# A change to a kernel

A Trainium2 kernel in raw Bass for eight cores. Each change is traced through the code before it is run; then its result is given, and at the end why.

## The inputs

From the reference program:

~~~python
kernel_name = 'mk_seq_preln_d1_jaxref_4096_885dcf'
def setup_inputs(seed: int = 0):
    np.random.seed(seed)
    _w = jnp.asarray
    def _L0_attn_setup():
        import jax, jax.numpy as jnp
        import numpy as np
        HDC_DIM = 4096
        N_HEADS = 4
        HEAD_DIM = HDC_DIM // N_HEADS
        def _ste_sign(w):
            alpha = jnp.mean(jnp.abs(w), axis=-1, keepdims=True)
            hard = alpha * jnp.sign(w)
            hard = jnp.where(hard == 0, alpha, hard)
            return jax.lax.stop_gradient(hard - w) + w
        key = jax.random.key(seed)
        kx, kq, kk, kv = jax.random.split(key, 4)
        B, T = (4, 2048)
        x = jax.random.normal(kx, (B, T, HDC_DIM), dtype=jnp.float32)
        bv_q = jax.random.normal(kq, (N_HEADS, HEAD_DIM), dtype=jnp.float32) * 0.02
        bv_k = jax.random.normal(kk, (N_HEADS, HEAD_DIM), dtype=jnp.float32) * 0.02
        bv_v = jax.random.normal(kv, (N_HEADS, HEAD_DIM), dtype=jnp.float32) * 0.02
        return {'x': x, 'bv_q': bv_q, 'bv_k': bv_k, 'bv_v': bv_v}
    _L0_attn_in = _L0_attn_setup()
    def _L0_ffn_setup():
        import jax, jax.numpy as jnp
        import numpy as np
        LORA_RANK = 16
        LORA_ALPHA = 16
        LORA_SCALE = LORA_ALPHA / LORA_RANK
        key = jax.random.key(seed)
        k1, k2, k3, k4, k5 = jax.random.split(key, 5)
        B, S, D_IN, D_OUT, N_LORA, R = (8, 2048, 4096, 4096, 3, LORA_RANK)
        std = 1.0 / np.sqrt(D_IN)
        x = jax.random.normal(k1, (B, S, D_IN), dtype=jnp.float32)
        weight = jax.random.truncated_normal(k2, -3.0, 3.0, (D_OUT, D_IN), dtype=jnp.float32) * std
        bias = jax.random.normal(k3, (D_OUT,), dtype=jnp.float32) * 0.01
        lora_A = jax.random.normal(k4, (N_LORA, R, D_IN), dtype=jnp.float32) * std
        lora_B = jax.random.normal(k5, (N_LORA, D_OUT, R), dtype=jnp.float32) * 0.02
        lora_start_indices = jnp.arange(4, dtype=jnp.int64) * 2
        return {'x': x, 'weight': weight, 'bias': bias, 'lora_A': lora_A, 'lora_B': lora_B, 'lora_start_indices': lora_start_indices}
    _L0_ffn_in = _L0_ffn_setup()
    _d = {
        "L0_attn_x": _L0_attn_in["x"],
        "L0_attn_bv_q": _L0_attn_in["bv_q"],
        "L0_attn_bv_k": _L0_attn_in["bv_k"],
        "L0_attn_bv_v": _L0_attn_in["bv_v"],
        "L0_ffn_weight": _L0_ffn_in["weight"],
        "L0_ffn_bias": _L0_ffn_in["bias"],
        "L0_ffn_lora_A": _L0_ffn_in["lora_A"],
        "L0_ffn_lora_B": _L0_ffn_in["lora_B"],
        "L0_ffn_lora_start_indices": _L0_ffn_in["lora_start_indices"],
    }
    _x0 = _d["L0_attn_x"]
    _d["L0_attn_x"] = jax.random.normal(jax.random.fold_in(jax.random.key(seed), 1), (1, 16384, 4096), dtype=_x0.dtype)
    del _x0
    return _d
~~~

## The kernel

This version passes the check below. Parts that the changes do not touch are left out, as marked.

~~~python
import contextlib
import numpy as np
import ml_dtypes
import concourse.bass as bass
import concourse.mybir as mybir
from concourse.bass_utils import run_bass_kernel_spmd
F32 = mybir.dt.float32
BF16 = mybir.dt.bfloat16
I32 = mybir.dt.int32
OP = mybir.AluOpType
AF = mybir.ActivationFunctionType
AX = mybir.AxisListType.X
T, D, H, HD = 16384, 4096, 4, 1024
NCORE = 8
NKG = 16
NQ = T // NCORE
NDC = 8
EPS = 1e-5
SIG_SCALE = 0.125
R = 7
KW = 144
AW = 528
_PROG_CACHE = {}
VIS = [(h, kg) for h in range(H) for kg in range(NKG - 1, -1, -1)]
NV = len(VIS)
def chunks(kg):
    n = NKG - kg
    s = -(-n // 4)
    out, lo = [], kg
    for c in range(s):
        w = n // s + (1 if c < n % s else 0)
        out.append((lo, lo + w))
        lo += w
    return out
CHUNKS = [chunks(kg) for _, kg in VIS]
SB = [sum(len(c) for c in CHUNKS[:f]) for f in range(NV + 1)]
TKG = [(0, 3), (3, 6), (6, 8)]
NT0 = 8 * NKG
def events(f):
    tk = [("tk", t, g) for t in range(8) for g in range(3)] if f + 1 < NV else []
    if f < 0:
        return tk
    s = len(CHUNKS[f])
    main = []
    for c in range(s + 1):
        if c < s:
            main += [("qk", c, t) for t in range(8)]
        if c >= 1:
            main += [("av", c - 1, dc) for dc in range(NDC)]
    out, n = [], 0
    room = len(main) - 4
    for i, ev in enumerate(main):
        out.append(ev)
        while n < len(tk) and (n + 1) * room <= (i + 1) * len(tk):
            out.append(tk[n])
            n += 1
    return out
EVENTS = {f: events(f) for f in range(-1, NV)}
def ring_loads():
    order = []
    def keys(f):
        for t in range(8):
            if VIS[f][0] == 0:
                order.extend([("st", f, t, q) for q in (1, 2, 3)])
            order.append(("v", f, t, 0))
    keys(0)
    for f in range(NV):
        h, kg = VIS[f]
        if h:
            order.append(("fl", h - 1, kg, 0))
        if f + 1 < NV:
            keys(f + 1)
    order.extend([("fl", H - 1, j, 0) for j in range(NKG)])
    return order
RING = ring_loads()
RING_AT = {what: n for n, what in enumerate(RING)}
FLUSH = ([(h, kg) for h in range(H - 1) for kg in range(NKG - 1, -1, -1)]
         + [(H - 1, j) for j in range(NKG)])
FLUSH_AT = {what: n for n, what in enumerate(FLUSH)}
NFL = len(FLUSH)
def build_program():
    nc = bass.Bass("TRN2", target_bir_lowering=False, dynamic_dma_scratch_size=2048)
    xk_d = nc.dram_tensor("xk", [NKG, 8, H, 128, HD], F32, kind="ExternalInput").ap()
    xq_d = nc.dram_tensor("xq", [H, NKG, 128, NDC * 128], F32, kind="ExternalInput").ap()
    wT_d = nc.dram_tensor("wT", [32, 128, 32 * 128], F32, kind="ExternalInput").ap()
    bvT_d = nc.dram_tensor("bvT", [128, 96], F32, kind="ExternalInput").ap()
    bia_d = nc.dram_tensor("biaT", [128, 32], F32, kind="ExternalInput").ap()
    lA_d = nc.dram_tensor("lAT", [128, 3 * 512], F32, kind="ExternalInput").ap()
    lB_d = nc.dram_tensor("lBT", [128, 3 * 512], F32, kind="ExternalInput").ap()
    lsi_d = nc.dram_tensor("lsi", [1, 4], I32, kind="ExternalInput").ap()
    ids_d = nc.dram_tensor("ids", [128, KW], BF16, kind="ExternalInput").ap()
    m16_d = nc.dram_tensor("m16", [128, 128], BF16, kind="ExternalInput").ap()
    y_d = nc.dram_tensor("y", [32, 128, NQ], F32, kind="ExternalOutput").ap()
    x1_d = nc.dram_tensor("x1", [NKG, 128, H, HD], BF16, kind="Internal").ap()
    be_d = nc.dram_tensor("be", [16, D], BF16, kind="Internal").ap()
    with contextlib.ExitStack() as SH:
        def sem(name):
            return SH.enter_context(nc.semaphore(name))
        d_bv, d_cst, d_lo, d_lsi, d_be = (sem("d_bv"), sem("d_cst"), sem("d_lo"), sem("d_lsi"),
                                          sem("d_be"))
        g_cst, s_abs, v_abs, p_al, v_bind = (sem("g_cst"), sem("s_abs"), sem("v_abs"), sem("p_al"),
                                             sem("v_bind"))
        v_be, v_as, p_as, v_pro = sem("v_be"), sem("v_as"), sem("p_as"), sem("v_pro")
        v_own, g_own = sem("v_own"), sem("g_own")
        d_ring = [sem(f"d_ring{i}") for i in range(R)]
        v_bn, v_st, g_r, s_v = sem("v_bn"), sem("v_st"), sem("g_r"), sem("s_v")
        p_tk, s_tk, v_tk, v_qg = sem("p_tk"), sem("s_tk"), sem("v_tk"), sem("v_qg")
        p_qk, s_sig, v_msk, p_av, v_acc = (sem("p_qk"), sem("s_sig"), sem("v_msk"), sem("p_av"),
                                           sem("v_acc"))
        v_fl = sem("v_fl")
        d_x1 = [sem("d_x10"), sem("d_x11")]
        d_x = [sem(f"d_x{i}") for i in range(4)]
# ... lines 113 to 119 left out
        def sb(stack, name, shape, dt):
            return stack.enter_context(nc.sbuf_tensor(name, shape, dt))
        ids = sb(SH, "ids_s", [128, KW], BF16)
        m16 = sb(SH, "m16_s", [128, 128], BF16)
        ones_f = sb(SH, "ones_f", [128, 128], F32)
        ones_b = sb(SH, "ones_b", [128, 128], BF16)
        epsc = sb(SH, "epsc", [128, 1], F32)
        bvT = sb(SH, "bvT_s", [128, 96], F32)
        gv = sb(SH, "gv", [128, 64], F32)
        biaT = sb(SH, "biaT_s", [128, 32], F32)
        aeT = sb(SH, "aeT", [128, 512], BF16)
        nasum = sb(SH, "nasum", [16, 1], F32)
        rc = sb(SH, "rc", [128, NT0], F32)
        nmr = sb(SH, "nmr", [128, NT0], F32)
        with contextlib.ExitStack() as PR:
            lA = sb(PR, "lA", [128, 1536], F32)
            lB = sb(PR, "lB", [128, 1536], F32)
            aef = sb(PR, "aef", [128, 512], F32)
            bef = sb(PR, "bef", [128, 512], F32)
            beb = sb(PR, "beb", [128, 512], BF16)
            lsi = sb(PR, "lsi_s", [128, 4], I32)
            lsf = sb(PR, "lsf", [128, 8], F32)
            w3 = sb(PR, "w3", [128, 3], F32)
            absw = sb(PR, "absw", [128, 96], F32)
            sgn = sb(PR, "sgn", [128, 96], F32)
            asum = sb(PR, "asum", [128, 16], F32)
            al = sb(PR, "al", [128, 12], F32)
            pmisc = PR.enter_context(nc.psum_tensor("pmisc", [128, 512], F32))
        with contextlib.ExitStack() as AT:
            acc = sb(AT, "acc", [128, NDC * NQ], F32)
            QgT = sb(AT, "QgT", [128, NDC * NQ], BF16)
            KT = [sb(AT, f"KT{i}", [128, 64 * KW], BF16) for i in range(2)]
            V = [sb(AT, f"V{i}", [128, 8 * HD], BF16) for i in range(2)]
            attn = [sb(AT, f"attn{i}", [128, 8 * AW], BF16) for i in range(2)]
            ring = [sb(AT, f"ring{i}", [128, HD], F32) for i in range(R)]
            x1o = [sb(AT, f"x1o{i}", [128, HD], BF16) for i in range(2)]
            st6 = [sb(AT, f"st6{i}", [128, 48], F32) for i in range(2)]
            mv = [sb(AT, f"mv{i}", [128, 4], F32) for i in range(4)]
            gt = sb(AT, "gt", [128, 4], F32)
            pqk = [AT.enter_context(nc.psum_tensor(f"pqk{i}", [128, 512], F32)) for i in range(3)]
            pav = [AT.enter_context(nc.psum_tensor(f"pav{i}", [128, 512], F32)) for i in range(3)]
            ptk = [AT.enter_context(nc.psum_tensor(f"ptk{i}", [128, 512], F32)) for i in range(2)]
        acc3 = acc[:, :].rearrange("p (dc q) -> p dc q", dc=NDC)
        QgT3 = QgT[:, :].rearrange("p (dc q) -> p dc q", dc=NDC)
        with contextlib.ExitStack() as FF:
            x1T = sb(FF, "x1T", [128, NKG * D], BF16)
# ... lines 166 to 176 left out
            py = [FF.enter_context(nc.psum_tensor(f"py{i}", [128, 512], F32)) for i in range(5)]
            pws = FF.enter_context(nc.psum_tensor("pws", [128, 512], F32))
            pu = FF.enter_context(nc.psum_tensor("pu", [128, 512], F32))
            pss = FF.enter_context(nc.psum_tensor("pss", [128, 512], F32))
        x1T4 = x1T[:, :].rearrange("p (j dc i) -> p j dc i", j=NKG, dc=32)
        sqb = [yb[:, 1024 * i:1024 * (i + 1)].bitcast(BF16) for i in range(2)]
        aeo = wb[1]
        def tk_done(E, k):
            if k < 3 * NT0:
                E.wait_ge(s_tk, k + 1)
            else:
                E.wait_ge(v_tk, k + 1 - 3 * NT0)
        def wait_attention(E):
            E.wait_ge(p_av, 8 * SB[NV])
            E.wait_ge(s_sig, 8 * SB[NV])
            E.wait_ge(s_v, 8 * NV)
            E.wait_ge(v_acc, 8 * SB[NV])
            E.wait_ge(v_fl, NFL)
            E.wait_ge(d_x1[0], 16 * (NFL // 2))
            E.wait_ge(d_x1[1], 16 * (NFL // 2))
        def sync(E):
            E.dma_start(out=bvT[:], in_=bvT_d).then_inc(d_bv, 16)
            E.dma_start(out=ids[:], in_=ids_d).then_inc(d_cst, 16)
            E.dma_start(out=m16[:], in_=m16_d).then_inc(d_cst, 16)
            E.dma_start(out=biaT[:], in_=bia_d).then_inc(d_cst, 16)
            E.dma_start(out=lsi[:], in_=lsi_d.partition_broadcast(128)).then_inc(d_lsi, 16)
            E.dma_start(out=lA[:], in_=lA_d).then_inc(d_lo, 16)
            E.dma_start(out=lB[:], in_=lB_d).then_inc(d_lo, 16)
            E.wait_ge(v_pro, 1)
            for n, (kind, a, b, q) in enumerate(RING):
                if n >= R:
                    kind0, a0, b0, q0 = RING[n - R]
                    if kind0 == "st":
                        E.wait_ge(v_bn, 4 * (8 * a0 + b0) + q0)
                    elif kind0 == "v":
                        E.wait_ge(s_v, 8 * a0 + b0 + 1)
                    else:
                        E.wait_ge(v_fl, FLUSH_AT[a0, b0] + 1)
                if kind == "fl":
                    src = xq_d[a, b]
                else:
                    h, kg = VIS[a]
                    src = xk_d[kg, b, q if kind == "st" else h]
                E.dma_start(out=ring[n % R][:], in_=src).then_inc(d_ring[n % R], 16)
            wait_attention(E)
            E.dma_start(out=wst[0][:], in_=wT_d[0]).then_inc(d_w[0], 16)
            for j in range(NKG):
                E.dma_start(out=x1T[:, D * j:D * (j + 1)],
                            in_=x1_d[j].rearrange("p h c -> p (h c)")).then_inc(d_x[j // 4], 16)
                if j == 3:
                    E.wait_ge(d_be, 16)
                    E.dma_start(out=beT[:], in_=be_d).then_inc(d_bt, 16)
                    E.dma_start(out=wst[1][:], in_=wT_d[1]).then_inc(d_w[1], 16)
            for ot in range(2, 32):
# ... lines 231 to 234 left out
        def gpsimd(E):
            own = 0
            def then_next(instruction):
                nonlocal own
                own += 1
                instruction.then_inc(g_own, 1)
                E.wait_ge(g_own, own)
            E.memset(ones_f[:], 1.0).then_inc(g_cst, 1)
            E.memset(ones_b[:], 1.0).then_inc(g_cst, 1)
            E.memset(epsc[:], EPS).then_inc(g_cst, 1)
            E.wait_ge(v_be, 1)
            E.dma_start(out=be_d.rearrange("r (a c) -> (r a) c", c=512), in_=beb[:]).then_inc(
                d_be, 16)
            for n in range(NT0):
                kg, t = VIS[n // 8][1], n % 8
                col = 8 * kg + t
                mean, ve0, sh = mv[n % 4][:, 0:1], mv[n % 4][:, 2:3], mv[n % 4][:, 3:4]
                r0, q0 = gt[:, 1:2], gt[:, 2:3]
                E.wait_ge(v_st, n + 1)
                then_next(E.tensor_scalar(out=r0.bitcast(I32), in0=sh.bitcast(I32), scalar1=-1.0,
                                          scalar2=float(0x5F3759DF), op0=OP.mult, op1=OP.add))
                for step in range(3):
                    then_next(E.tensor_scalar(out=q0, in0=r0, scalar1=r0, scalar2=ve0,
                                              op0=OP.mult, op1=OP.mult))
                    then_next(E.tensor_scalar(out=q0, in0=q0, scalar1=-0.5, scalar2=1.5,
                                              op0=OP.mult, op1=OP.add))
                    dst = rc[:, col:col + 1] if step == 2 else r0
                    then_next(E.tensor_scalar(out=dst, in0=r0, scalar1=q0, scalar2=None,
                                              op0=OP.mult))
                E.tensor_scalar(out=nmr[:, col:col + 1], in0=mean, scalar1=rc[:, col:col + 1],
                                scalar2=-1.0, op0=OP.mult, op1=OP.mult).then_inc(g_r, 1)
            for n, (h, j) in enumerate(FLUSH):
                E.wait_ge(v_fl, n + 1)
                E.dma_start(out=x1_d[j, :, h, :], in_=x1o[n % 2][:]).then_inc(d_x1[n % 2], 16)
            wait_attention(E)
            E.memset(aeo[:], 1.0).then_inc(g_ae, 1)
# ... lines 271 to 278 left out
        def vector(E):
            own = 0
            def then_next(instruction):
                nonlocal own
                own += 1
                instruction.then_inc(v_own, 1)
                E.wait_ge(v_own, own)
            E.wait_ge(d_bv, 16)
            then_next(E.tensor_scalar(out=sgn[:], in0=bvT[:], scalar1=0.0, scalar2=2.0,
                                      op0=OP.is_ge, op1=OP.mult))
# ... lines 289 to 291 left out
            E.reduce_sum(al[:], absw[:, :].rearrange("p (n c) -> p n c", c=NDC),
                         axis=AX).then_inc(v_abs, 1)
            E.wait_ge(p_al, 1)
            then_next(E.tensor_scalar_mul(al[:], pmisc[:, 0:12], 1.0 / HD))
            for n in range(12):
                i = E.tensor_scalar_mul(bvT[:, 8 * n:8 * n + 8], sgn[:, 8 * n:8 * n + 8],
                                        al[:, n:n + 1])
            then_next(i)
            E.tensor_mul(gv[:, 0:32], bvT[:, 0:32], bvT[:, 32:64])
            E.tensor_copy(gv[:, 32:64], bvT[:, 64:96]).then_inc(v_bind, 1)
            E.wait_ge(d_lsi, 16)
            then_next(E.tensor_copy(lsf[:, 0:4], lsi[:]))
            then_next(E.tensor_single_scalar(lsf[:, 0:4], lsf[:, 0:4], 0.0, OP.is_le))
            then_next(E.reduce_sum(lsf[:, 4:5], lsf[:, 0:4], axis=AX))
            E.memset(w3[:, 0:1], 2.0)
            E.memset(w3[:, 1:2], 3.0)
            then_next(E.memset(w3[:, 2:3], 4.0))
            then_next(E.tensor_single_scalar(w3[:], w3[:], lsf[:, 4:5], OP.subtract))
            then_next(E.tensor_mul(w3[:], w3[:], w3[:]))
            then_next(E.tensor_scalar(out=w3[:], in0=w3[:], scalar1=-1.0, scalar2=1.0,
                                      op0=OP.mult, op1=OP.add))
            then_next(E.tensor_relu(w3[:], w3[:]))
            E.wait_ge(d_lo, 32)
            for src, dst, fin in ((lB, bef, beb), (lA, aef, aeT)):
                then_next(E.tensor_scalar_mul(dst[:], src[:, 0:512], w3[:, 0:1]))
                for i in (1, 2):
                    then_next(E.scalar_tensor_tensor(
                        out=dst[:], in0=src[:, 512 * i:512 * (i + 1)], scalar=w3[:, i:i + 1],
                        in1=dst[:], op0=OP.mult, op1=OP.add))
                if fin is beb:
                    E.tensor_copy(fin[:], dst[:]).then_inc(v_be, 1)
                else:
                    then_next(E.tensor_copy(fin[:], dst[:]))
            E.reduce_sum(asum[:], aeT[:, :].rearrange("p (dc r) -> p r dc", r=16),
                         axis=AX).then_inc(v_as, 1)
            E.wait_ge(p_as, 1)
            E.wait_ge(v_bind, 1)
            E.wait_ge(d_be, 16)
            E.wait_ge(d_cst, 48)
            E.wait_ge(g_cst, 3)
            E.tensor_scalar_mul(nasum[:], pmisc[0:16, 16:17], -1.0).then_inc(v_pro, 1)
            def stat(n):
                if n >= NT0:
                    return
                f, t = n // 8, n % 8
                for q in range(4):
                    what = ("st", f, t, q + 1) if q < 3 else ("v", f, t, 0)
                    m = RING_AT[what]
                    E.wait_ge(d_ring[m % R], 16 * (m // R + 1))
                    E.bn_stats(out=st6[n % 2][:, 12 * q:12 * q + 6], in_=ring[m % R][:, 0:512])
                    E.bn_stats(out=st6[n % 2][:, 12 * q + 6:12 * q + 12],
                               in_=ring[m % R][:, 512:1024]).then_inc(v_bn, 1)
                E.wait_ge(v_bn, 4 * (n + 1))
                if n >= 4:
                    E.wait_ge(g_r, n - 3)
                then_next(E.bn_aggr(out=mv[n % 4][:, 0:2], in_=st6[n % 2][:]))
                then_next(E.tensor_scalar(out=mv[n % 4][:, 2:3], in0=mv[n % 4][:, 1:2],
                                          scalar1=EPS, scalar2=None, op0=OP.add))
                E.tensor_single_scalar(mv[n % 4][:, 3:4].bitcast(I32),
                                       mv[n % 4][:, 2:3].bitcast(I32), 1,
                                       OP.logical_shift_right).then_inc(v_st, 1)
            def flush(h, j):
                n = FLUSH_AT[h, j]
                m = RING_AT["fl", h, j, 0]
                f = 16 * h + 15
                c = next(c for c, (lo, hi) in enumerate(CHUNKS[f]) if lo <= j < hi)
                E.wait_ge(d_ring[m % R], 16 * (m // R + 1))
                E.wait_ge(v_acc, 8 * (SB[f] + c + 1))
                if n >= 2:
                    E.wait_ge(d_x1[n % 2], 16 * (n // 2))
                for dc in range(NDC):
                    i = E.scalar_tensor_tensor(
                        out=x1o[n % 2][:, 128 * dc:128 * (dc + 1)],
                        in0=acc3[:, dc, 128 * j:128 * (j + 1)],
                        scalar=gv[:, 32 + 8 * h + dc:33 + 8 * h + dc],
                        in1=ring[m % R][:, 128 * dc:128 * (dc + 1)], op0=OP.mult, op1=OP.add)
                i.then_inc(v_fl, 1)
            stat(0)
            stat(1)
            for f in range(-1, NV):
                h, kg = VIS[f] if f >= 0 else (0, NKG)
                if h:
                    flush(h - 1, kg)
                for what, a, b in EVENTS[f]:
                    if what == "tk":
                        n = 8 * (f + 1) + a
                        k = 3 * n + b
                        if b == 0:
                            stat(n + 2)
                        if n >= NT0:
                            lo, hi = TKG[b]
                            E.wait_ge(p_tk, k + 1)
                            E.tensor_copy(
                                KT[(f + 1) % 2][:, KW * (8 * a + lo):KW * (8 * a + hi)],
                                ptk[k % 2][:, 0:KW * (hi - lo)]).then_inc(v_tk, 1)
                        if a == 7 and b == 2:
                            hn, kn = VIS[f + 1]
# ... lines 389 to 399 left out
                    elif what == "qk":
                        if a == 0 and b == 7:
# ... lines 402 to 404 left out
                            E.tensor_tensor(
                                blk, blk, m16[:, :].rearrange("p (t c) -> p t c", c=16),
                                OP.mult).then_inc(v_msk, 1)
                    else:
                        s = SB[f] + a
                        n = 8 * s + b
                        lo, hi = CHUNKS[f][a]
                        w = 128 * (hi - lo)
                        E.wait_ge(p_av, n + 1)
                        if f:
                            E.wait_ge(v_acc, 8 * SB[f])
                        else:
                            E.wait_ge(d_be, 16)
                        off = 0
                        if a == 0:
                            if h:
                                E.wait_ge(v_fl, FLUSH_AT[h - 1, kg] + 1)
                            i = E.tensor_copy(acc3[:, b, 128 * lo:128 * (lo + 1)],
                                              pav[n % 3][:, 0:128])
                            off = 128
                        if w > off:
                            dst = acc3[:, b, 128 * lo + off:128 * hi]
                            i = E.tensor_tensor(dst, pav[n % 3][:, off:w], dst, OP.add)
                        i.then_inc(v_acc, 1)
                        if f == NV - 1 and b == 7:
                            for j in range(lo, hi):
                                flush(h, j)
            wait_attention(E)
            E.wait_ge(g_ae, 1)
            E.tensor_copy(aeo[:, :].rearrange("p (dc c) -> p dc c", dc=32)[:, :, 0:16],
                          aeT[:, :].rearrange("p (dc r) -> p dc r", r=16)).then_inc(v_ae, 1)
            def square(n):
                qc, b = n // 8, n % 8
                if b == 1:
                    E.wait_ge(d_x[qc], 16 * 4)
                if n >= 2:
                    E.wait_ge(p_sq, n - 1)
                src = x1T4[:, 4 * qc:4 * qc + 4, 4 * b:4 * b + 4, :]
                E.tensor_tensor(
                    sqb[n % 2].rearrange("p (j dc i) -> p j dc i", j=4, dc=4), src, src,
                    OP.mult).then_inc(v_sq, 1)
            def wsum_part(ot):
                E.wait_ge(s_wb, ot + 1)
                if ot >= 2:
                    E.wait_ge(p_ws, ot - 1)
                E.reduce_sum(wred[ot % 2][:],
                             wb[ot % 2][:, :].rearrange("p (dc o) -> p o dc", dc=32),
                             axis=AX).then_inc(v_wr, 1)
            def row_stats(qc):
                cols = slice(512 * qc, 512 * (qc + 1))
                m, r = nmrb[:, cols], rb[:, cols]
# ... lines 456 to 458 left out
                E.scalar_tensor_tensor(out=uT[:, cols], in0=nmrb[0:16, cols], scalar=nasum[:],
                                       in1=pu[0:16, :], op0=OP.mult, op1=OP.add).then_inc(v_u, 1)
                then_next(E.tensor_mul(t1[:], m, m))
                E.wait_ge(p_sq, 8 * (qc + 1))
                then_next(E.scalar_tensor_tensor(out=ve[:], in0=pss[:], scalar=1.0 / D, in1=t1[:],
                                                 op0=OP.mult, op1=OP.subtract))
                E.tensor_scalar(out=ve[:], in0=ve[:], scalar1=EPS, scalar2=None,
                                op0=OP.add).then_inc(v_ve, 1)
                E.wait_ge(s_sd, qc + 1)
                then_next(E.reciprocal(r, t1[:]))
# ... lines 469 to 473 left out
                E.scalar_tensor_tensor(out=m, in0=m, scalar=-1.0, in1=r,
                                       op0=OP.mult, op1=OP.mult).then_inc(v_r, 1)
                E.wait_ge(v_r, qc + 1)
            def out_tile(ot, qc):
                n = 4 * ot + qc
                cols = slice(512 * qc, 512 * (qc + 1))
                y = yb[:, cols]
                if qc == 0:
                    E.wait_ge(p_ws, ot + 1)
                    E.tensor_copy(wsum[ot % 2][:], pws[:, 0:1]).then_inc(v_ws, 1)
                    E.wait_ge(v_ws, ot + 1)
                E.wait_ge(p_y, n + 1)
                if ot:
                    E.wait_ge(d_y[qc], 16 * ot)
                E.tensor_tensor(y, py[n % 5][:], rb[:, cols], OP.mult).then_inc(v_p, 1)
                E.wait_ge(v_p, n + 1)
                then_next(E.scalar_tensor_tensor(out=y, in0=nmrb[:, cols], scalar=wsum[ot % 2][:],
                                                 in1=y, op0=OP.mult, op1=OP.add))
                y3 = y.rearrange("p (j i) -> p j i", j=4)
                E.scalar_tensor_tensor(
                    out=y3, in0=x1T4[:, 4 * qc:4 * qc + 4, ot, :], scalar=biaT[:, ot:ot + 1],
                    in1=y3, op0=OP.add, op1=OP.add).then_inc(v_y, 1)
            for qc in range(4):
                for b in range(1, 8, 2):
# ... lines 498 to 502 left out
            for ot in range(32):
                for qc in range(4):
                    out_tile(ot, qc)
                if ot + 2 < 32:
                    wsum_part(ot + 2)
        def scalar(E):
            E.wait_ge(d_bv, 16)
            E.activation(out=absw[:], in_=bvT[:], func=AF.Abs).then_inc(s_abs, 1)
            E.wait_ge(v_pro, 1)
            def make_v(n):
                f, t = n // 8, n % 8
                h, kg = VIS[f]
                m = RING_AT["v", f, t, 0]
                col = 8 * kg + t
                E.wait_ge(d_ring[m % R], 16 * (m // R + 1))
                if h == 0:
                    E.wait_ge(g_r, n + 1)
# ... lines 520 to 524 left out
            for f in range(-1, NV):
                if f + 1 < NV:
                    make_v(8 * (f + 1))
                for what, a, b in EVENTS[f]:
                    if what == "tk":
# ... lines 530 to 533 left out
                        if n < NT0:
                            lo, hi = TKG[b]
                            E.wait_ge(p_tk, k + 1)
                            E.copy(KT[(f + 1) % 2][:, KW * (8 * a + lo):KW * (8 * a + hi)],
                                   ptk[k % 2][:, 0:KW * (hi - lo)]).then_inc(s_tk, 1)
                    elif what == "qk":
                        s = SB[f] + a
# ... lines 541 to 550 left out
            wait_attention(E)
            def cast_w(ot):
                E.wait_ge(d_w[ot % 2], 16 * (ot // 2 + 1))
                if ot == 1:
                    E.wait_ge(p_u, 4)
                if ot >= 2:
                    E.wait_ge(p_y, 4 * (ot - 1))
                    E.wait_ge(v_wr, ot - 1)
                E.copy(wb[ot % 2][:, 0:2048], wst[ot % 2][:, 0:2048])
                E.copy(wb[ot % 2][:, 2048:4096], wst[ot % 2][:, 2048:4096]).then_inc(s_wb, 1)
# ... lines 561 to 576 left out
        def tensor(E):
            E.wait_ge(g_cst, 3)
            E.wait_ge(v_abs, 1)
            E.matmul(pmisc[:, 0:12], ones_f[:], al[:], start=True, stop=True).then_inc(p_al, 1)
            E.wait_ge(v_as, 1)
            E.matmul(pmisc[0:16, 16:17], asum[:], ones_f[:, 0:1], start=True,
                     stop=True).then_inc(p_as, 1)
            E.wait_ge(v_pro, 1)
            for f in range(-1, NV):
                for what, a, b in EVENTS[f]:
                    if what == "tk":
                        n = 8 * (f + 1) + a
                        k = 3 * n + b
                        lo, hi = TKG[b]
                        if b == 0:
                            E.wait_ge(s_v, n + 1)
# ... lines 593 to 619 left out
                    else:
# ... lines 621 to 630 left out
                        for t in range(8):
                            off = 16 * t if a == 0 else 0
                            i = E.matmul(
                                pav[n % 3][:, off:w],
                                V[f % 2][:, HD * t + 128 * b:HD * t + 128 * (b + 1)],
                                attn[s % 2][:, 512 * t + off:512 * t + w],
                                start=(t == 0), stop=(t == 7))
                        i.then_inc(p_av, 1)
            wait_attention(E)
            E.wait_ge(v_ae, 1)
            def product(ot, qc):
                n = 4 * ot + qc
                if n >= 5:
                    E.wait_ge(v_p, n - 4)
                if qc == 0:
                    E.wait_ge(s_wb, ot + 1)
                for dc in range(32):
                    E.matmul(py[n % 5][:], wb[ot % 2][:, 128 * dc:128 * (dc + 1)],
                             x1T4[:, 4 * qc:4 * qc + 4, dc, :], start=(dc == 0), stop=False)
            def low_rank(ot, qc):
                n = 4 * ot + qc
                E.matmul(py[n % 5][:], beT[:, 128 * ot:128 * (ot + 1)],
                         uT[:, 512 * qc:512 * (qc + 1)], start=False, stop=True).then_inc(p_y, 1)
            def weight_sums(ot):
                E.wait_ge(v_wr, ot + 1)
                if ot:
                    E.wait_ge(v_ws, ot)
                E.matmul(pws[:, 0:1], wred[ot % 2][:], ones_f[:, 0:1], start=True,
                         stop=True).then_inc(p_ws, 1)
            E.wait_ge(d_bt, 16)
            for qc in range(4):
# ... lines 662 to 699 left out
def _stage_inputs(inputs):
# ... lines 701 to 704 left out
    lA = np.asarray(inputs["L0_ffn_lora_A"], np.float32)
    lB = np.asarray(inputs["L0_ffn_lora_B"], np.float32)
    lsi = np.asarray(inputs["L0_ffn_lora_start_indices"]).astype(np.int32).reshape(1, 4)
    shared = {
        "xk": np.ascontiguousarray(x.reshape(NKG, 8, 128, H, HD).transpose(0, 1, 3, 2, 4)),
        "wT": np.ascontiguousarray(
            wgt.reshape(32, 128, 32, 128).transpose(0, 3, 2, 1)).reshape(32, 128, D),
        "bvT": np.ascontiguousarray(bv.reshape(96, 128).T),
        "biaT": np.ascontiguousarray(bia.T),
        "lAT": np.ascontiguousarray(
            lA.reshape(3, 16, 32, 128).transpose(3, 0, 2, 1)).reshape(128, 3 * 512),
        "lBT": np.ascontiguousarray(
            lB.transpose(0, 2, 1).reshape(3, 128, 512).transpose(1, 0, 2)).reshape(128, 3 * 512),
        "lsi": lsi,
    }
    p, i = np.arange(128)[:, None], np.arange(16)[None, :]
    in_maps = []
    for c in range(NCORE):
        xo = x[c::NCORE].reshape(NKG, 128, H, NDC, 128)
        ids = np.zeros((128, KW), ml_dtypes.bfloat16)
        ids[:, 0:128] = np.eye(128)
        ids[:, 128:] = p == 8 * i + c
        in_maps.append({
# ... lines 728 to 731 left out
            "m16": np.ascontiguousarray(
                np.tile(p <= 8 * i + c, (1, 8)).astype(ml_dtypes.bfloat16)),
        })
    return in_maps
def kernel(**inputs):
    in_maps = _stage_inputs(inputs)
    if "nc" not in _PROG_CACHE:
        _PROG_CACHE["nc"] = build_program()
    nc = _PROG_CACHE["nc"]
    res = run_bass_kernel_spmd(nc, in_maps, core_ids=list(range(NCORE)))
    out = np.empty((T, D), np.float32)
    for c in range(NCORE):
        y = np.asarray(res.results[c]["y"])
        out[c::NCORE] = y.reshape(D, NQ).T
    return out.reshape(1, T, D)
~~~

## The check

Each version is built for the chip and then run in the instruction-level simulator with its race detector on. The run must end, and the outputs must be finite and agree with the reference within bounds. A version can fail by a data race, a semaphore race, a deadlock, NaN or inf, wrong values, a read of memory that it has not written, or a refusal by the build. The simulator fills memory that was never written with NaN and refuses most reads of bytes that still belong to an earlier tile.

## Change 1, to the kernel above

~~~diff
--- before.py
+++ after.py
@@ -56,6 +56,7 @@
             n += 1
     return out
 EVENTS = {f: events(f) for f in range(-1, NV)}
+LV = 8
 def ring_loads():
     order = []
     def keys(f):
@@ -68,6 +69,8 @@
         h, kg = VIS[f]
         if h:
             order.append(("fl", h - 1, kg, 0))
+        if f == LV:
+            order.extend([("lo", i, 0, 0) for i in range(3)])
         if f + 1 < NV:
             keys(f + 1)
     order.extend([("fl", H - 1, j, 0) for j in range(NKG)])
@@ -85,8 +88,7 @@
     wT_d = nc.dram_tensor("wT", [32, 128, 32 * 128], F32, kind="ExternalInput").ap()
     bvT_d = nc.dram_tensor("bvT", [128, 96], F32, kind="ExternalInput").ap()
     bia_d = nc.dram_tensor("biaT", [128, 32], F32, kind="ExternalInput").ap()
-    lA_d = nc.dram_tensor("lAT", [128, 3 * 512], F32, kind="ExternalInput").ap()
-    lB_d = nc.dram_tensor("lBT", [128, 3 * 512], F32, kind="ExternalInput").ap()
+    lo_d = nc.dram_tensor("lo", [3, 128, 1024], F32, kind="ExternalInput").ap()
     lsi_d = nc.dram_tensor("lsi", [1, 4], I32, kind="ExternalInput").ap()
     ids_d = nc.dram_tensor("ids", [128, KW], BF16, kind="ExternalInput").ap()
     m16_d = nc.dram_tensor("m16", [128, 128], BF16, kind="ExternalInput").ap()
@@ -96,11 +98,11 @@
     with contextlib.ExitStack() as SH:
         def sem(name):
             return SH.enter_context(nc.semaphore(name))
-        d_bv, d_cst, d_lo, d_lsi, d_be = (sem("d_bv"), sem("d_cst"), sem("d_lo"), sem("d_lsi"),
-                                          sem("d_be"))
+        d_bv, d_cst, d_lsi, d_be = sem("d_bv"), sem("d_cst"), sem("d_lsi"), sem("d_be")
         g_cst, s_abs, v_abs, p_al, v_bind = (sem("g_cst"), sem("s_abs"), sem("v_abs"), sem("p_al"),
                                              sem("v_bind"))
-        v_be, v_as, p_as, v_pro = sem("v_be"), sem("v_as"), sem("p_as"), sem("v_pro")
+        v_lo, v_be, v_as, p_as, v_pro = (sem("v_lo"), sem("v_be"), sem("v_as"), sem("p_as"),
+                                         sem("v_pro"))
         v_own, g_own = sem("v_own"), sem("g_own")
         d_ring = [sem(f"d_ring{i}") for i in range(R)]
         v_bn, v_st, g_r, s_v = sem("v_bn"), sem("v_st"), sem("g_r"), sem("s_v")
@@ -131,18 +133,13 @@
         nasum = sb(SH, "nasum", [16, 1], F32)
         rc = sb(SH, "rc", [128, NT0], F32)
         nmr = sb(SH, "nmr", [128, NT0], F32)
+        lsi = sb(SH, "lsi_s", [128, 4], I32)
+        lsf = sb(SH, "lsf", [128, 8], F32)
+        w3 = sb(SH, "w3", [128, 3], F32)
+        asum = sb(SH, "asum", [128, 16], F32)
         with contextlib.ExitStack() as PR:
-            lA = sb(PR, "lA", [128, 1536], F32)
-            lB = sb(PR, "lB", [128, 1536], F32)
-            aef = sb(PR, "aef", [128, 512], F32)
-            bef = sb(PR, "bef", [128, 512], F32)
-            beb = sb(PR, "beb", [128, 512], BF16)
-            lsi = sb(PR, "lsi_s", [128, 4], I32)
-            lsf = sb(PR, "lsf", [128, 8], F32)
-            w3 = sb(PR, "w3", [128, 3], F32)
             absw = sb(PR, "absw", [128, 96], F32)
             sgn = sb(PR, "sgn", [128, 96], F32)
-            asum = sb(PR, "asum", [128, 16], F32)
             al = sb(PR, "al", [128, 12], F32)
             pmisc = PR.enter_context(nc.psum_tensor("pmisc", [128, 512], F32))
         with contextlib.ExitStack() as AT:
@@ -152,13 +149,16 @@
             V = [sb(AT, f"V{i}", [128, 8 * HD], BF16) for i in range(2)]
             attn = [sb(AT, f"attn{i}", [128, 8 * AW], BF16) for i in range(2)]
             ring = [sb(AT, f"ring{i}", [128, HD], F32) for i in range(R)]
-            x1o = [sb(AT, f"x1o{i}", [128, HD], BF16) for i in range(2)]
+            x1o2 = sb(AT, "x1o", [128, 2 * HD], BF16)
             st6 = [sb(AT, f"st6{i}", [128, 48], F32) for i in range(2)]
-            mv = [sb(AT, f"mv{i}", [128, 4], F32) for i in range(4)]
+            mv = [sb(AT, f"mv{i}", [128, 2], F32) for i in range(4)]
             gt = sb(AT, "gt", [128, 4], F32)
+            beb = sb(AT, "beb", [128, 512], BF16)
             pqk = [AT.enter_context(nc.psum_tensor(f"pqk{i}", [128, 512], F32)) for i in range(3)]
             pav = [AT.enter_context(nc.psum_tensor(f"pav{i}", [128, 512], F32)) for i in range(3)]
             ptk = [AT.enter_context(nc.psum_tensor(f"ptk{i}", [128, 512], F32)) for i in range(2)]
+        x1o = [x1o2[:, HD * i:HD * (i + 1)] for i in range(2)]
+        comb = x1o2[:, :].bitcast(F32)
         acc3 = acc[:, :].rearrange("p (dc q) -> p dc q", dc=NDC)
         QgT3 = QgT[:, :].rearrange("p (dc q) -> p dc q", dc=NDC)
         with contextlib.ExitStack() as FF:
@@ -200,9 +200,6 @@
             E.dma_start(out=m16[:], in_=m16_d).then_inc(d_cst, 16)
             E.dma_start(out=biaT[:], in_=bia_d).then_inc(d_cst, 16)
             E.dma_start(out=lsi[:], in_=lsi_d.partition_broadcast(128)).then_inc(d_lsi, 16)
-            E.dma_start(out=lA[:], in_=lA_d).then_inc(d_lo, 16)
-            E.dma_start(out=lB[:], in_=lB_d).then_inc(d_lo, 16)
-            E.wait_ge(v_pro, 1)
             for n, (kind, a, b, q) in enumerate(RING):
                 if n >= R:
                     kind0, a0, b0, q0 = RING[n - R]
@@ -210,10 +207,14 @@
                         E.wait_ge(v_bn, 4 * (8 * a0 + b0) + q0)
                     elif kind0 == "v":
                         E.wait_ge(s_v, 8 * a0 + b0 + 1)
+                    elif kind0 == "lo":
+                        E.wait_ge(v_lo, a0 + 1)
                     else:
                         E.wait_ge(v_fl, FLUSH_AT[a0, b0] + 1)
                 if kind == "fl":
                     src = xq_d[a, b]
+                elif kind == "lo":
+                    src = lo_d[a]
                 else:
                     h, kg = VIS[a]
                     src = xk_d[kg, b, q if kind == "st" else h]
@@ -242,16 +243,14 @@
             E.memset(ones_f[:], 1.0).then_inc(g_cst, 1)
             E.memset(ones_b[:], 1.0).then_inc(g_cst, 1)
             E.memset(epsc[:], EPS).then_inc(g_cst, 1)
-            E.wait_ge(v_be, 1)
-            E.dma_start(out=be_d.rearrange("r (a c) -> (r a) c", c=512), in_=beb[:]).then_inc(
-                d_be, 16)
             for n in range(NT0):
                 kg, t = VIS[n // 8][1], n % 8
                 col = 8 * kg + t
-                mean, ve0, sh = mv[n % 4][:, 0:1], mv[n % 4][:, 2:3], mv[n % 4][:, 3:4]
-                r0, q0 = gt[:, 1:2], gt[:, 2:3]
+                mean, var = mv[n % 4][:, 0:1], mv[n % 4][:, 1:2]
+                ve0, r0, q0 = gt[:, 0:1], gt[:, 1:2], gt[:, 2:3]
                 E.wait_ge(v_st, n + 1)
-                then_next(E.tensor_scalar(out=r0.bitcast(I32), in0=sh.bitcast(I32), scalar1=-1.0,
+                then_next(E.tensor_scalar(out=ve0, in0=var, scalar1=EPS, scalar2=None, op0=OP.add))
+                then_next(E.tensor_scalar(out=r0.bitcast(I32), in0=ve0.bitcast(I32), scalar1=-0.5,
                                           scalar2=float(0x5F3759DF), op0=OP.mult, op1=OP.add))
                 for step in range(3):
                     then_next(E.tensor_scalar(out=q0, in0=r0, scalar1=r0, scalar2=ve0,
@@ -263,6 +262,9 @@
                                               op0=OP.mult))
                 E.tensor_scalar(out=nmr[:, col:col + 1], in0=mean, scalar1=rc[:, col:col + 1],
                                 scalar2=-1.0, op0=OP.mult, op1=OP.mult).then_inc(g_r, 1)
+            E.wait_ge(v_be, 1)
+            E.dma_start(out=be_d.rearrange("r (a c) -> (r a) c", c=512), in_=beb[:]).then_inc(
+                d_be, 16)
             for n, (h, j) in enumerate(FLUSH):
                 E.wait_ge(v_fl, n + 1)
                 E.dma_start(out=x1_d[j, :, h, :], in_=x1o[n % 2][:]).then_inc(d_x1[n % 2], 16)
@@ -299,37 +301,37 @@
             then_next(i)
             E.tensor_mul(gv[:, 0:32], bvT[:, 0:32], bvT[:, 32:64])
             E.tensor_copy(gv[:, 32:64], bvT[:, 64:96]).then_inc(v_bind, 1)
-            E.wait_ge(d_lsi, 16)
-            then_next(E.tensor_copy(lsf[:, 0:4], lsi[:]))
-            then_next(E.tensor_single_scalar(lsf[:, 0:4], lsf[:, 0:4], 0.0, OP.is_le))
-            then_next(E.reduce_sum(lsf[:, 4:5], lsf[:, 0:4], axis=AX))
-            E.memset(w3[:, 0:1], 2.0)
-            E.memset(w3[:, 1:2], 3.0)
-            then_next(E.memset(w3[:, 2:3], 4.0))
-            then_next(E.tensor_single_scalar(w3[:], w3[:], lsf[:, 4:5], OP.subtract))
-            then_next(E.tensor_mul(w3[:], w3[:], w3[:]))
-            then_next(E.tensor_scalar(out=w3[:], in0=w3[:], scalar1=-1.0, scalar2=1.0,
-                                      op0=OP.mult, op1=OP.add))
-            then_next(E.tensor_relu(w3[:], w3[:]))
-            E.wait_ge(d_lo, 32)
-            for src, dst, fin in ((lB, bef, beb), (lA, aef, aeT)):
-                then_next(E.tensor_scalar_mul(dst[:], src[:, 0:512], w3[:, 0:1]))
-                for i in (1, 2):
-                    then_next(E.scalar_tensor_tensor(
-                        out=dst[:], in0=src[:, 512 * i:512 * (i + 1)], scalar=w3[:, i:i + 1],
-                        in1=dst[:], op0=OP.mult, op1=OP.add))
-                if fin is beb:
-                    E.tensor_copy(fin[:], dst[:]).then_inc(v_be, 1)
-                else:
-                    then_next(E.tensor_copy(fin[:], dst[:]))
-            E.reduce_sum(asum[:], aeT[:, :].rearrange("p (dc r) -> p r dc", r=16),
-                         axis=AX).then_inc(v_as, 1)
-            E.wait_ge(p_as, 1)
             E.wait_ge(v_bind, 1)
-            E.wait_ge(d_be, 16)
             E.wait_ge(d_cst, 48)
             E.wait_ge(g_cst, 3)
-            E.tensor_scalar_mul(nasum[:], pmisc[0:16, 16:17], -1.0).then_inc(v_pro, 1)
+            E.memset(nasum[:], 0.0).then_inc(v_pro, 1)
+            def adapters():
+                E.wait_ge(d_lsi, 16)
+                then_next(E.tensor_copy(lsf[:, 0:4], lsi[:]))
+                then_next(E.tensor_single_scalar(lsf[:, 0:4], lsf[:, 0:4], 0.0, OP.is_le))
+                then_next(E.reduce_sum(lsf[:, 4:5], lsf[:, 0:4], axis=AX))
+                E.memset(w3[:, 0:1], 2.0)
+                E.memset(w3[:, 1:2], 3.0)
+                then_next(E.memset(w3[:, 2:3], 4.0))
+                then_next(E.tensor_single_scalar(w3[:], w3[:], lsf[:, 4:5], OP.subtract))
+                then_next(E.tensor_mul(w3[:], w3[:], w3[:]))
+                then_next(E.tensor_scalar(out=w3[:], in0=w3[:], scalar1=-1.0, scalar2=1.0,
+                                          op0=OP.mult, op1=OP.add))
+                then_next(E.tensor_relu(w3[:], w3[:]))
+                for i in range(3):
+                    m = RING_AT["lo", i, 0, 0]
+                    E.wait_ge(d_ring[m % R], 16 * (m // R + 1))
+                    if i == 0:
+                        E.tensor_scalar_mul(comb, ring[m % R][:], w3[:, 0:1]).then_inc(v_lo, 1)
+                    else:
+                        E.scalar_tensor_tensor(
+                            out=comb, in0=ring[m % R][:], scalar=w3[:, i:i + 1], in1=comb,
+                            op0=OP.mult, op1=OP.add).then_inc(v_lo, 1)
+                    E.wait_ge(v_lo, i + 1)
+                E.tensor_copy(beb[:], comb[:, 512:1024]).then_inc(v_be, 1)
+                then_next(E.tensor_copy(aeT[:], comb[:, 0:512]))
+                E.reduce_sum(asum[:], aeT[:, :].rearrange("p (dc r) -> p r dc", r=16),
+                             axis=AX).then_inc(v_as, 1)
             def stat(n):
                 if n >= NT0:
                     return
@@ -344,12 +346,7 @@
                 E.wait_ge(v_bn, 4 * (n + 1))
                 if n >= 4:
                     E.wait_ge(g_r, n - 3)
-                then_next(E.bn_aggr(out=mv[n % 4][:, 0:2], in_=st6[n % 2][:]))
-                then_next(E.tensor_scalar(out=mv[n % 4][:, 2:3], in0=mv[n % 4][:, 1:2],
-                                          scalar1=EPS, scalar2=None, op0=OP.add))
-                E.tensor_single_scalar(mv[n % 4][:, 3:4].bitcast(I32),
-                                       mv[n % 4][:, 2:3].bitcast(I32), 1,
-                                       OP.logical_shift_right).then_inc(v_st, 1)
+                E.bn_aggr(out=mv[n % 4][:], in_=st6[n % 2][:]).then_inc(v_st, 1)
             def flush(h, j):
                 n = FLUSH_AT[h, j]
                 m = RING_AT["fl", h, j, 0]
@@ -359,6 +356,8 @@
                 E.wait_ge(v_acc, 8 * (SB[f] + c + 1))
                 if n >= 2:
                     E.wait_ge(d_x1[n % 2], 16 * (n // 2))
+                else:
+                    E.wait_ge(v_as, 1)
                 for dc in range(NDC):
                     i = E.scalar_tensor_tensor(
                         out=x1o[n % 2][:, 128 * dc:128 * (dc + 1)],
@@ -372,6 +371,8 @@
                 h, kg = VIS[f] if f >= 0 else (0, NKG)
                 if h:
                     flush(h - 1, kg)
+                if f == LV:
+                    adapters()
                 for what, a, b in EVENTS[f]:
                     if what == "tk":
                         n = 8 * (f + 1) + a
@@ -413,8 +414,6 @@
                         E.wait_ge(p_av, n + 1)
                         if f:
                             E.wait_ge(v_acc, 8 * SB[f])
-                        else:
-                            E.wait_ge(d_be, 16)
                         off = 0
                         if a == 0:
                             if h:
@@ -430,6 +429,8 @@
                             for j in range(lo, hi):
                                 flush(h, j)
             wait_attention(E)
+            E.wait_ge(p_as, 1)
+            then_next(E.tensor_scalar_mul(nasum[:], pws[0:16, 1:2], -1.0))
             E.wait_ge(g_ae, 1)
             E.tensor_copy(aeo[:, :].rearrange("p (dc c) -> p dc c", dc=32)[:, :, 0:16],
                           aeT[:, :].rearrange("p (dc r) -> p dc r", r=16)).then_inc(v_ae, 1)
@@ -578,9 +579,6 @@
             E.wait_ge(g_cst, 3)
             E.wait_ge(v_abs, 1)
             E.matmul(pmisc[:, 0:12], ones_f[:], al[:], start=True, stop=True).then_inc(p_al, 1)
-            E.wait_ge(v_as, 1)
-            E.matmul(pmisc[0:16, 16:17], asum[:], ones_f[:, 0:1], start=True,
-                     stop=True).then_inc(p_as, 1)
             E.wait_ge(v_pro, 1)
             for f in range(-1, NV):
                 for what, a, b in EVENTS[f]:
@@ -637,6 +635,9 @@
                                 start=(t == 0), stop=(t == 7))
                         i.then_inc(p_av, 1)
             wait_attention(E)
+            E.wait_ge(v_as, 1)
+            E.matmul(pws[0:16, 1:2], asum[:], ones_f[:, 0:1], start=True,
+                     stop=True).then_inc(p_as, 1)
             E.wait_ge(v_ae, 1)
             def product(ot, qc):
                 n = 4 * ot + qc
@@ -711,10 +712,9 @@
             wgt.reshape(32, 128, 32, 128).transpose(0, 3, 2, 1)).reshape(32, 128, D),
         "bvT": np.ascontiguousarray(bv.reshape(96, 128).T),
         "biaT": np.ascontiguousarray(bia.T),
-        "lAT": np.ascontiguousarray(
-            lA.reshape(3, 16, 32, 128).transpose(3, 0, 2, 1)).reshape(128, 3 * 512),
-        "lBT": np.ascontiguousarray(
-            lB.transpose(0, 2, 1).reshape(3, 128, 512).transpose(1, 0, 2)).reshape(128, 3 * 512),
+        "lo": np.ascontiguousarray(np.concatenate(
+            [lA.reshape(3, 16, 32, 128).transpose(0, 3, 2, 1).reshape(3, 128, 512),
+             lB.transpose(0, 2, 1).reshape(3, 128, 512)], axis=2)),
         "lsi": lsi,
     }
     p, i = np.arange(128)[:, None], np.arange(16)[None, :]
~~~

### Trace

1. Hunks in order.
 - `LV = 8`; three `("lo", i, 0, 0)` entries enter `RING` at f == 8, after any `fl` and before `keys(f + 1)`.
 - DRAM inputs `lA_d` and `lB_d` become `lo_d` [3, 128, 1024].
 - Semaphore `d_lo` goes and `v_lo` arrives.
 - `lsi`, `lsf`, `w3`, `asum` move to SH; `lA`, `lB`, `aef`, `bef` go; `beb` moves to AT.
 - `x1o` becomes two halves of `x1o2`, with the fp32 view `comb`; `mv` narrows to two columns.
 - `sync`: the two LoRA loads and `E.wait_ge(v_pro, 1)` go; the ring gains a `lo` source and a `v_lo` release.
 - `gpsimd`: EPS and the seed are computed there; the `be` store moves after the NT0 loop.
 - `vector`: the prologue shrinks, `adapters()` is added at f == LV, `stat` ends on `bn_aggr`, `flush` waits `v_as` for n < 2, the f == 0 `d_be` wait goes, and `nasum` is taken late from `pws`.
 - `tensor`: the `asum` matmul moves from `pmisc` to `pws[0:16, 1:2]`, after `wait_attention`.
 - Host: `lo` is packed as A then B.

2. Lost `v_pro` wait in `sync`. Can a ring load now overwrite prologue tiles? PR holds `absw` and `sgn` (384 bytes each) and `al` (48), 816 bytes in all. AT opens at the same place with `acc`, which is 8 * 2048 * 4 = 65536 bytes, so PR lies entirely under `acc`. The `ring` tiles are allocated far above it. `acc` is first written by `vector` after `p_av`, long past its own reads of `absw` and `sgn`. The `al` read by the PE is behind `E.wait_ge(p_al, 1)`, which `vector` passes in the prologue. No overlap reaches the ring.

3. Space. AT: 65536 + 32768 + 36864 + 32768 + 16896 + 28672 + 4096 + 384 + 32 + 16 + 1024 = 219056. SH: 4136 before plus 16 + 32 + 12 + 64 = 4260. The sum is 223316 bytes. The page on SBUF gives 224 KiB active, 229376 bytes; the kernel's `dynamic_dma_scratch_size=2048` would leave 227328, if that size is what is reserved. That leaves 4012 bytes for alignment. The FF total cannot be formed, since its lines are partly left out.

4. `stat` without `then_next`. `bn_aggr` for n reads `st6[n % 2]`, and `stat(n + 2)` rewrites it. Is that write ordered? Between them stands `E.wait_ge(v_bn, 4 * (n + 2))` in `stat(n + 1)`, met by a `bn_stats` queued behind `bn_aggr` n. The Trainium skill's TensorE page calls the VectorE queue strict FIFO, and the same wait already covers the unsignalled first `bn_stats` of each pair. For `mv`, n = 4 waits `g_r >= 1`, which the last reader of slot 0 increments. The reuse is held by those two waits.

5. GpSimd seed. `ve0` is now `gt[:, 0:1]`, written and waited through `g_own` before `ve0.bitcast(I32)` is read. With -0.5 as multiplier the value is about half of 0x3F800000, subtracted from the magic constant in fp32. The skill's GPSIMD page says the ordinary elementwise path computes in fp32, so the difference from the shifted form is rounding that three Newton steps absorb.

6. The ring with the new entries. What order does each side use? For h == 0, `keys(f)` appends 8 * 4 = 32 entries and there are no `fl` entries. `keys(0)` takes 0..31; loop trips f = 0..7 append `keys(1)`..`keys(8)`, so entries 0..287 are ordinary. At f == 8 the three `lo` entries take 288, 289, 290, and `keys(9)` begins at 291: f = 9, t = 0 is 291..294 and t = 1 is 295..298.

7. Producer side. R = 7. Load 295 goes to slot 295 % 7 = 1, and so does 288 (288 % 7 = 1). Before issuing load 295, `sync` looks at `RING[288]`, kind `lo`, a0 = 0, and executes `E.wait_ge(v_lo, a0 + 1)`, that is `v_lo >= 1`. Loads 291..294 wait on entries 284..287, the ordinary t = 7 entries of f = 8, so those can be issued. The loop in `sync` is in order, so nothing past 294 is issued until `v_lo` reaches 1.

8. Consumer side. Where is `v_lo` first incremented? Only in `adapters()`, at `.then_inc(v_lo, 1)` for i == 0. That is called by `if f == LV: adapters()`, at the top of trip f = 8, before EVENTS[8] but after all of EVENTS[7].

9. Does EVENTS[7] need anything past 290? In its `tk` events, `n = 8 * (f + 1) + a` is 64..71, and `if b == 0: stat(n + 2)` runs statistics 66..73. All 24 `tk` events are emitted: kg = 8 gives 8 groups, s = 2, main = 32, room = 28, and the inner loop has inserted all 24 by i + 1 = 28. So a = 6 runs `stat(72)` (f = 9, t = 0, entries 291..294), and a = 7 runs `stat(73)` (f = 9, t = 1, entries 295..298).

10. Following `stat(73)`, q = 0: `what = ("st", 9, 1, 1)`, m = 295, and the wait is `d_ring[1] >= 16 * (295 // 7 + 1)` = 16 * 43 = 688. Slot 1 has received entries 1, 8, ..., 288, which is 42 loads, so 672 at most. The 43rd is load 295, which `sync` holds until `v_lo >= 1`. `vector` cannot reach `adapters()` until `stat(73)` returns. The cycle is closed: `vector` waits on a DMA, `sync` waits on `vector`.

11. Could another engine break it? `v_lo` has no other increment in the printed lines, and the added code is complete in the diff. The semaphore `d_ring[1]` is incremented only by ring loads. The statistics lookahead of two tiles needs eight entries beyond the `lo` group, while with the three `lo` entries unconsumed only four later ones fit in seven slots. This does not depend on timing.

12. Remaining places. `comb` views 2 * 1024 bf16 as 1024 fp32, matching `lo_d[a]`; `x1o` is first flushed behind `v_as`. The late `pws` matmul is read after `p_as`, and `vector` raises `v_ae` after that read, ahead of the PE's later `pws` use. The moved `be` store waits `v_be`, and `sync` waits `d_be` before loading `beT`. `nasum` is rewritten under `then_next` before `row_stats`. Parts of `gpsimd`, `scalar`, `tensor`, `make_v`, `row_stats`, `sync` and `_stage_inputs` are left out; none is needed for the cycle.

13. Weighing. The cycle of steps 7 to 10 is met at f = 7 on every schedule, before any output is produced, and no earlier fault was found. The forecast is that the run stops with `vector` waiting for `d_ring[1] >= 688` and `sync` for `v_lo >= 1`.

Verdict before the run: it deadlocks (chance of passing: 3 in 100).

### Result

The version deadlocked.

~~~text
DeadlockException: Deadlock detected!
simulate(): machine quiescent with 5 timeline(s) still parked — deadlock:
  Core 0: DVE waits for SP, SP waits for DVE.
  Core 0: DVE is stuck at I-7071 (EventSemaphore, just before kernel.py:343): d_ring1 (Sem117) is 672 and must be >= 688. SP I-635 (DMACopy, kernel.py:221) would add 16, but comes 1 instruction after I-634, where SP is stuck; 95 more instructions would add to it.
  Core 0: SP is stuck at I-634 (EventSemaphore, just before kernel.py:221): v_lo (Sem109) is 0 and must be >= 1. DVE I-7134 (TensorScalarPtr, kernel.py:325) would add 1, but comes 63 instructions after I-7071, where DVE is stuck; 2 more instructions would add to it.
  Core 0: PE is stuck at I-24782 (EventSemaphore, just before kernel.py:631): v_acc (Sem135) is 90 and must be >= 91. DVE I-7088 (TensorTensor, kernel.py:426) would add 1, but comes 17 instructions after I-7071, where DVE is stuck; 1189 more instructions would add to it.
  Core 0: PL is stuck at I-3818 (EventSemaphore, just before kernel.py:252): v_st (Sem124) is 73 and must be >= 74. DVE I-7085 (BNStatsAggregate, kernel.py:349) would add 1, but comes 14 instructions after I-7071, where DVE is stuck; 54 more instructions would add to it.
  Core 0: ACT is stuck at I-18079 (EventSemaphore, just before kernel.py:523): p_av (Sem134) is 93 and must be >= 96. PE I-24790 (Matmult, kernel.py:631) would add 1, but comes 8 instructions after I-24782, where PE is stuck; 1186 more instructions would add to it.
~~~

## Trying a fix

Steps 7 to 10 found it: DVE needs d_ring1 >= 688, held at 672 because SP awaits v_lo >= 1. `LV = 15` puts `lo` behind every statistics entry. The dropped f == 0 wait on `d_be` may also have left `beb` unguarded against FF writes; a `d_be` wait in `wait_attention` would guard it.

~~~diff
--- before.py
+++ after.py
@@ -57,5 +57,5 @@
     return out
 EVENTS = {f: events(f) for f in range(-1, NV)}
-LV = 8
+LV = 15
 def ring_loads():
     order = []
@@ -193,4 +193,5 @@
             E.wait_ge(v_acc, 8 * SB[NV])
             E.wait_ge(v_fl, NFL)
+            E.wait_ge(d_be, 16)
             E.wait_ge(d_x1[0], 16 * (NFL // 2))
             E.wait_ge(d_x1[1], 16 * (NFL // 2))
~~~

The `lo` entries become 512 to 514, after all of `keys(15)`; only `v` entries for f = 16 follow. `stat(127)` is finished in EVENTS[14], and `adapters()` at f = 15 still precedes the first flush, which waits `v_as`. Nothing before the store in `gpsimd` waits for `d_be`, so the added wait should close no cycle. The FF layout and left-out engine lines remain a moderate risk, as do faults the deadlock hid. Chance of passing: 86 in 100.

The patched version passed the check.

The run confirms that the cycle is gone and that the check passes, not that `beb` was at risk (not run on a chip). `LV = 15` cures the fault and keeps the change. The `d_be` wait in `wait_attention` was not tested alone and may be needless; the try's "unguarded" guesses at the left-out FF lines. The forecast's "only `v` entries for f = 16 follow" is false: `fl` and later `v` entries also follow.

## Why change 1 failed

In one in-order stream, a wait blocks everything behind it; the rule comes from the loop in `sync`. Before the change, no entry's release stood behind a wait for a load that itself needed that release, or the ring would have stopped then too; after it, the release of entry 288 stands in `vector` behind the wait for load 295. A chip would hang likewise, since the Trainium skill's page on hangs lists unsatisfiable semaphore waits as a cause (not run).

The trace in hindsight. The forecast was right, and steps 6 to 10 decided it; they hold against the code and the message. Step 3 left the FF space open because its lines are left out; that this version built settles whether it fits, not which FF tile lies over `beb`. The trace noted the lost f == 0 `d_be` wait in step 1, and step 12 looked only at the path to `beT`, not at later writes over `beb`. Whether that was a fault this run does not show, since it tested both hunks together. The patched version passed, so the doubts in steps 2, 4 and 5 did not fail the check in the simulator; step 5's claim that Newton steps "absorb" the rounding was asserted there, not computed. No chip run settles any of them.

To carry over. When a new entry joins an in-order ring of slots, compare the first load that must wait for its release with every consumer that runs before that release, lookahead such as `stat(n + 2)` included.
